# A change to a kernel

A Trainium2 kernel in raw Bass. Each change is traced through the code before it is run; then its result is given, and at the end why.

## The inputs

From the reference program:

~~~python
kernel_name = 'mk_decoder_postln_d2_seqx_r4_c6d460'
~~~

The reference program's inputs, by name, type and shape:

~~~text
x: float32 [4, 512, 512]
ctx_1024: float32 [4, 512, 256]
L0_attn_q_w: float32 [512, 512]
L0_attn_q_b: float32 [512]
L0_attn_k_w: float32 [512, 512]
L0_attn_k_b: float32 [512]
L0_attn_v_w: float32 [512, 512]
L0_attn_v_b: float32 [512]
L0_attn_o_w: float32 [512, 512]
L0_attn_o_b: float32 [512]
L0_xattn_in_proj_w: float32 [512, 256]
L0_xattn_conv_w: float32 [512, 1, 4]
L0_xattn_conv_b: float32 [512]
L0_xattn_x_proj_w: float32 [48, 512]
L0_xattn_dt_proj_w: float32 [512, 16]
L0_xattn_dt_proj_b: float32 [512]
L0_xattn_A_log: float32 [512, 16]
L0_xattn_D: float32 [512]
L0_ffn_w_fc: float32 [1280, 512]
L0_ffn_w_proj: float32 [512, 1280]
L1_attn_weight_qkv: float32 [768, 512]
L1_attn_weight_proj: float32 [512, 512]
L1_xattn_Wq: float32 [512, 2048]
L1_xattn_Wk: float32 [256, 2048]
L1_xattn_Wv: float32 [256, 2048]
L1_xattn_Wo: float32 [2048, 512]
L1_xattn_gq: float32 [128]
L1_xattn_gk: float32 [128]
L1_ffn_lut: float32 [16]
L1_ffn_gate_idx: int32 [1376, 512]
L1_ffn_up_idx: int32 [1376, 512]
L1_ffn_down_idx: int32 [512, 1376]
~~~

## The kernel

This version passes the check below. Parts that the changes do not touch are left out, as marked.

~~~python
from contextlib import ExitStack
import numpy as np
import concourse.bass as bass
from concourse import mybir
F32 = mybir.dt.float32
F32R = mybir.dt.float32r
I32 = mybir.dt.int32
U32 = mybir.dt.uint32
ALU = mybir.AluOpType
ACT = mybir.ActivationFunctionType
AX = mybir.AxisListType
P = 128
B, S, D = 4, 512, 512
KD = D // P
NT = S // P
# ... lines 16 to 26 left out
XH, XD = 16, 128
# ... lines 28 to 43 left out
START = 1
STORED0 = 16
def after(c, per, k):
    return c * per + k
# ... lines 48 to 59 left out
def build(nc, io, stages=5):
# ... lines 61 to 66 left out
    with ExitStack() as ctx:
# ... lines 68 to 205 left out
        def hold(eng):
            eng.sem_inc(passed, 1)
        def ln_first(dve, T, k, free, psum, x, scalar=None):
# ... lines 209 to 211 left out
            else:
                dve.scalar_tensor_tensor(rsum[:, k, :], psum, scalar, x, ALU.mult, ALU.add)\
# ... lines 214 to 217 left out
            hold(dve)
            dve.bn_aggr(mv[:, k, :], st6[:, k, 0:6]).then_inc(ln_moments, 1)
        def ln_pool(pool, T, k):
            pool.wait_ge(ln_moments, START + T + 1)
            hold(pool)
# ... lines 223 to 225 left out
        def ln_last(dve, T, k, dst):
            dve.wait_ge(ln_rstd, START + T + 1)
            dve.tensor_scalar(dst, rsum[:, k, :], mv[:, k, 0:1], rstd[:, k, 0:1],
                              ALU.subtract, ALU.mult).then_inc(ln_out, 1)
# ... lines 230 to 322 left out
        p4 = s4("p4", [P, NT, S])
        w_hi3 = Space(nc, s4.at)("w_hi3", [P, 2, D], F32R); w_lo3 = Space(nc, s4.at + 2 * 4 * D)("w_lo3", [P, 2, D], F32R)
        pT = s4("pT", [P, NT, S])
        sm4 = s4("sm4", [P, 16])
# ... lines 327 to 351 left out
        rs_ready = sem("rs_ready"); p_ready = sem("p_ready")
# ... lines 353 to 381 left out
        def _(sp):
# ... lines 383 to 415 left out
            for c in range(B):
# ... lines 417 to 424 left out
                hold(sp)
# ... lines 426 to 571 left out
        def _(pe):
# ... lines 573 to 828 left out
            if stages >= 4:
# ... lines 830 to 912 left out
                def turn_weights(c, hh):
                    pe.wait_ge(p_ready, START + after(c, 4 * XH, 4 * hh + 4))
                    for k in range(NT):
                        d = bank4(c, "pT", hh, k)
                        for t in range(NT):
                            m = pe.transpose(d[:, t * P:(t + 1) * P], p4[:, t, k * P:(k + 1) * P], ident[:, :])
# ... lines 919 to 1038 left out
        def _(act):
# ... lines 1040 to 1259 left out
            if stages >= 4:
                act.wait_ge(stage_loaded[3], START + L0[3])
                for c in range(B):
                    for p in (c % 2,):
# ... lines 1264 to 1286 left out
                        def exps(hh):
                            for t in range(NT):
                                act.wait_ge(nmax_ready, START + after(c, 4 * XH, 4 * hh + t + 1))
                                act.activation(p4[:, t, :], bank[4 + t][:, :], ACT.Exp, bias=sm4[:, 4 + t:5 + t],
                                               scale=rq[:, hh % 2, 1, t:t + 1], accum_out=sm4[:, 8 + t:9 + t]).then_inc(p_exp, 1)
# ... lines 1292 to 1369 left out
            if stages >= 5:
# ... lines 1371 to 1373 left out
                act.wait_ge(p_ready, START + B * 4 * XH)
# ... lines 1375 to 1418 left out
        def _(dve):
# ... lines 1420 to 1436 left out
            dve.tensor_scalar(A[:, :, :], A[:, :, :], -1.0, None, ALU.mult).then_inc(A_neg, 1)
            dve.tensor_scalar(qbn[:, :], qb[:, :], -1.0, None, ALU.mult).then_inc(A_neg, 1)
# ... lines 1439 to 1441 left out
            def conv(c, et):
                d, free = full("in", c, et)
                dve.wait_ge(du_ready, START + after(c, KI, 0))
                dve.tensor_scalar(u[:, et, :], d[:, :], cw[:, et, KW - 1:KW], None, ALU.mult).then_inc(conv_step, 1)
                for j in range(KW - 2, -1, -1):
                    late = KW - 1 - j
                    dve.wait_ge(conv_step, START + after(c, 3 * KI, 3 * et + late))
                    dve.scalar_tensor_tensor(u[:, et, late:], d[:, 0:S - late], cw[:, et, j:j + 1], u[:, et, late:],
                                             ALU.mult, ALU.add).then_inc(conv_step if j else free, 1)
# ... lines 1451 to 1471 left out
            def unit(c, U):
# ... lines 1473 to 1476 left out
                for n in range(2):
                    dve.wait_ge(dA_ready, START + 2 * G + n + 1)
                    dve.tensor_tensor_scan(h[:, s, n, :], bank[2 + n][:, :], h[:, s, n, :], 0.0,
                                           ALU.mult, ALU.add).then_inc(scanned, 1)
# ... lines 1481 to 1483 left out
                dve.tensor_tensor(h[:, s, :, :], h[:, s, :, :], Cb[:, w % 2, :, :], ALU.mult).then_inc(hC_ready, 1)
            def key_value(c, g):
                d, free = full("kv", c, g // 3)
                a = g % 3 * (P + 2)
                dve.tensor_tensor(kvb[:, g, :], d[:, a:a + P], blockmask[:, :], ALU.mult).then_inc(kv_masked, 1)
                m = dve.tensor_tensor(ksb[:, g, :], hmask[:, g, :], d[:, a + P:a + P + 1].to_broadcast([P, H0]), ALU.mult)
# ... lines 1490 to 1497 left out
            def attended(c, g):
                d, free = full("at", c, g)
                dve.wait_ge(*FREED["spread", c, g])
                dve.tensor_tensor(er[:, g // 2, g % 2, :], d[:, :], er[:, g // 2, g % 2, :], ALU.mult).then_inc(free, 1)
# ... lines 1502 to 1507 left out
            def gated(c):
                for et in range(KI):
                    dve.wait_ge(y_added, START + after(c, NU, NU - KI + et + 1))
                    dve.wait_ge(silu_ready, START + after(c, 2, et // 2 + 1))
                    dve.tensor_tensor(yacc[:, et, :], bank[4 + et][:, :], yacc[:, et, :], ALU.mult).then_inc(y_gated, 1)
# ... lines 1513 to 1523 left out
            dve.tensor_scalar(parts[:, 0:1], parts[:, 0:1], -1.0, None, ALU.mult).then_inc(parts_set, 1)
            for j in range(3):
                dve.tensor_scalar(pick[:, j, :], ones[0:6, :], parts[:, 1 + j:2 + j], None, ALU.mult)
            for et in range(KI):
                dve.tensor_scalar(diagD[:, et, :], ident[:, :], Dc[:, et:et + 1], None, ALU.mult).then_inc(D_ready, 1)
            dve.wait_ge(parts_set, START + 3)
            dve.wait_ge(rows_hi, START + 1)
            dve.scalar_tensor_tensor(rows[:, :], rows[:, :], parts[:, 0:1], rows_in[0:6, :], ALU.mult, ALU.add).then_inc(rows_ready, 1)
# ... lines 1532 to 1593 left out
            if stages >= 2:
# ... lines 1595 to 1599 left out
                dve.tensor_scalar(am[:, 1, 0:2], bank[6][:, 0:2], 1.0 / (D * F0), 1e-5, ALU.mult, ALU.max).then_inc(thr_set, 1)
                dve.wait_ge(thr_set, START + 1)
                dve.tensor_scalar(am[:, 1, 2:4], am[:, 1, 0:2], 0.7, None, ALU.mult).then_inc(thr_set, 1)
                dve.wait_ge(thr_set, START + 2)
                dve.tensor_scalar(am[:, 0, 2:4], am[:, 1, 2:4], -1.0, None, ALU.mult).then_inc(thr_set, 1)
# ... lines 1605 to 1615 left out
                for c in range(B):
                    for p in (c % 2,):
# ... lines 1618 to 1620 left out
                        for f in range(KF0):
                            dve.wait_ge(a_done, START + A0[1] + after(c, PER_A[1], 4 + f + 1))
                            dve.wait_ge(h_ready, START + after(c, KF0, max(0, f - 1)))
                            dve.tensor_tensor(h2[:, f % 2, :], hr[:, f % 2, :], hr[:, f % 2, :], ALU.mult).then_inc(h2_ready, 1)
# ... lines 1625 to 1632 left out
            if stages >= 3:
                dve.wait_ge(stage_loaded[2], START + L0[2])
                for c in range(B):
                    for p in (c % 2,):
# ... lines 1637 to 1653 left out
                        def attend(c, b):
# ... lines 1655 to 1660 left out
                            dve.tensor_tensor(s, s, r.rearrange("p (n a) -> p n a", a=1).to_broadcast([P, H0, b + 1]),
                                              ALU.mult).then_inc(p3_ready, 1)
# ... lines 1663 to 1666 left out
                            dve.tensor_tensor(dst, weight(b, 0), part(c, 0, (QPK + 1) * HD, 1).to_broadcast([P, KVH, QPK, HD]), ALU.mult)\
# ... lines 1668 to 1708 left out
            if stages >= 4:
                dve.wait_ge(stage_loaded[3], START + L0[3])
                dve.tensor_tensor(g2[:, 2:3], g2[:, 0:1], g2[:, 1:2], ALU.mult).then_inc(g2_ready, 1)
# ... lines 1712 to 1728 left out
                def choose(s, m, other, n, done):
                    dve.wait_ge(lut_step, START + 19 * n + done)
                    hold(dve)
# ... lines 1732 to 1763 left out
                        dve.wait_ge(w_rounded, START + KD + k + 1)
                        dve.tensor_tensor(wu_lo[:, k, :], wu[:, k, :], wu_hi[:, k, :], ALU.subtract).then_inc(up_split, 1)
                def y_rest(c):
                    for k in range(KD):
                        dve.wait_ge(a_done, START + A0[4] + after(c, PER_A[4], k + 1))
                        dve.tensor_tensor(y_lo[:, k, :], bank[k][:, :], y_hi[:, k, :], ALU.subtract).then_inc(y_split, 1)
                for c in range(B):
                    for p in (c % 2,):
                        def key_norms(c, g, tiles):
                            for t in tiles:
                                n = 4 * g + t
                                dve.wait_ge(a_done, evicted4(c, "k", g, t))
                                dve.wait_ge(k_sum, START + after(c, 16, max(0, n - 1)))
                                dve.wait_ge(ln_out, START + T0[3] + after(c if g else max(0, c - 1), 4, 0))
                                dve.tensor_tensor(rsum[:, t % 2, :], kt4[:, t, :], kt4[:, t, :], ALU.mult).then_inc(k_square, 1)
                                dve.wait_ge(k_square, START + after(c, 16, n + 1))
                                dve.tensor_reduce(kss[:, t, :], rsum[:, t % 2, :].rearrange("p (n d) -> p n d", d=XD), AX.X, ALU.add)\
                                    .then_inc(k_sum, 1)
                                dve.wait_ge(k_sum, START + after(c, 16, n + 1))
                                dve.tensor_scalar(kss[:, t, :], kss[:, t, :], 1.0 / XD, LN_EPS, ALU.mult, ALU.add).then_inc(k_mean, 1)
                        def key_scale(c, g):
                            for t in range(NT):
                                dve.wait_ge(k_pow, START + after(c, 16, 4 * g + t + 1))
                                v = kt4[:, t, :].rearrange("p (n d) -> p n d", d=XD)
                                dve.tensor_tensor(v, v, kss[:, t, :].rearrange("p (n a) -> p n a", a=1).to_broadcast([P, 4, XD]),
                                                  ALU.mult).then_inc(k_scaled, 1)
                        def query_mean(c, hh):
                            dve.wait_ge(rq_full, START + after(c, XH, hh + 1))
                            dve.wait_ge(p_exp, START + after(c, 4 * XH, max(0, 4 * hh - 4)))
                            dve.tensor_scalar(rq[:, hh % 2, 0, :], bank[3][:, 0:4], 1.0 / XD, LN_EPS, ALU.mult, ALU.add).then_inc(rq_raw, 1)
                        def q_rest(c, hh):
                            dve.wait_ge(a_done, evicted4(c, "q", hh))
                            dve.tensor_tensor(q_lo[:, :], bank[TILES4[c, "q", hh] % 3][:, :], q_hi[:, :], ALU.subtract).then_inc(q_split, 1)
                        def k_rest(c, hh):
                            dve.wait_ge(k_rounded, START + after(c, XH, hh + 1))
                            dve.tensor_tensor(k_lo[:, :], kr[:, :], k_hi[:, :], ALU.subtract).then_inc(k_split, 1)
                        def wxq_rest(n):
                            dve.wait_ge(wxq_rounded, START + n + 1)
                            dve.tensor_tensor(wxq_lo[:, n % 2, :, :], wxq[:, n % 2, :, :], wxq_hi[:, n % 2, :, :], ALU.subtract).then_inc(wxq_split, 1)
                        def wxk_rest(n):
                            dve.wait_ge(wxk_rounded, START + n + 1)
                            dve.tensor_tensor(wxk_lo, wxk[:, :, :], wxk_hi, ALU.subtract).then_inc(wxk_split, 1)
                        def wxv_rest(n):
                            dve.wait_ge(wxv_rounded, START + n + 1)
                            dve.tensor_tensor(wxv_lo, wxv[:, :, :], wxv_hi, ALU.subtract).then_inc(wxv_split, 1)
                        def ctx_rest(n):
                            dve.wait_ge(ctx_rounded, START + n + 1)
                            dve.tensor_tensor(ctx_lo[:, :, :], ctx4[:, :, :], ctx_hi[:, :, :], ALU.subtract).then_inc(ctx_split, 1)
                        def x3_rest(c, ks):
                            for k in ks:
                                dve.wait_ge(a_done, evicted4(c, "x", k))
                                dve.tensor_tensor(x_lo3[:, k, :], bank[TILES4[c, "x", k] % 3][:, :], x_hi3[:, k, :], ALU.subtract).then_inc(x3_split, 1)
                        def out_rest(hh):
                            dve.wait_ge(o_rounded, START + after(c, XH, hh + 1))
                            dve.tensor_tensor(o_lo3[:, hh % 2, :], oT[:, hh, :], o_hi3[:, hh % 2, :], ALU.subtract)
                            dve.tensor_tensor(w_lo3[:, hh % 2, :], woh[:, hh % 2, :], w_hi3[:, hh % 2, :], ALU.subtract).then_inc(o_split, 1)
                        if c == 0:
                            ctx_rest(0)
                            wxk_rest(0)
                            wxv_rest(0)
                            wxq_rest(0)
                            wxq_rest(1)
                            key_norms(0, 0, range(NT))
                            x3_rest(0, range(KD))
                            key_scale(0, 0)
                            q_rest(0, 0)
                            k_rest(0, 0)
                            query_mean(0, 0)
                        for hh in range(XH):
                            for t in range(NT):
                                n = 4 * hh + t
                                dve.wait_ge(v_full, START + V0[3] + after(c, PER_V[3], n + 1))
                                dve.tensor_reduce(sm4[:, t:t + 1], bank[4 + t][:, :], AX.X, ALU.max).then_inc(max_ready, 1)
                                if t == 0:
                                    dve.wait_ge(rq_pow, START + after(c, XH, hh + 1))
                                dve.wait_ge(max_ready, START + after(c, 4 * XH, n + 1))
                                dve.scalar_tensor_tensor(sm4[:, 4 + t:5 + t], sm4[:, t:t + 1], -1.0, rq[:, hh % 2, 1, t:t + 1],
                                                         ALU.mult, ALU.mult).then_inc(nmax_ready, 1)
                            if hh % 4 == 3 and hh < XH - 1:
                                key_scale(c, hh // 4 + 1)
# ... lines 1844 to 1852 stand in the diff
                            if hh % 4 == 0:
                                masks(n)
                            if hh % 4 == 2 and two:
                                second_pair(n + 1)
                            if hh + 1 < XH:
                                k_rest(c, hh + 1)
                                query_mean(c, hh + 1)
                            if hh % 4 == 0:
                                first_pair(n)
                                second_pair(n)
                            if hh % 4 == 1:
                                third_pair(n)
                                fourth_pair(n)
                            if hh % 4 == 1 and two:
                                masks(n + 1)
                                first_pair(n + 1)
                            if hh % 4 == 2 and two:
                                third_pair(n + 1)
                            if hh % 4 == 3 and two:
                                fourth_pair(n + 1)
                            if c == 0 and hh % 4 == 0 and hh // 4 + 1 < GROUPS:
                                wxv_rest(hh // 4 + 1)
                            if c == 0 and hh % 4 == 1 and hh // 4 + 1 < GROUPS:
                                wxk_rest(hh // 4 + 1)
                            if c == 0 and hh + 2 < XH:
                                wxq_rest(hh + 2)
                            if hh % 4 == 2 and hh // 4 < 3:
                                key_norms(c, hh // 4 + 1, range(NT))
                            if hh == 12 and c + 1 < B:
                                ctx_rest(c + 1)
                        if c < B - 1:
                            n = FIRST[c] + sum(LUTS[c])
                            for hh in range(XH):
                                out_rest(hh)
                                if hh == 1:
                                    x3_rest(c + 1, (0, 1))
                                if hh == 2:
                                    x3_rest(c + 1, (2, 3))
                                if 3 <= hh < 7:
                                    key_norms(c + 1, 0, (hh - 3,))
                                if hh == 7:
                                    masks(n)
                                if hh == 8:
                                    key_scale(c + 1, 0)
                                if hh == 9:
                                    first_pair(n)
                                if hh == 10:
                                    second_pair(n)
                                if hh == 11:
                                    q_rest(c + 1, 0)
                                if hh == 12:
                                    third_pair(n)
                                if hh == 13:
                                    k_rest(c + 1, 0)
                                    query_mean(c + 1, 0)
                                if hh == 14:
                                    fourth_pair(n)
                        if c == B - 1 and stages >= 5:
                            split_weights()
                            dve.wait_ge(v_full, START + V0[4])
                            y_rest(0)
                        dve.wait_ge(stored, STORED0 + 48 * B + 16 * c)
                        norms(3, c, lambda t: bank[4 + t][:, :], lambda t: xc[:, p, t, :], lambda t: xo[:, t, :], 0, 4 * XH)
            if stages >= 5:
                for c in range(B):
                    for p in (c % 2,):
                        for f, f0, fw in tiles(F1):
                            dve.wait_ge(a_done, START + A0[4] + after(c, PER_A[4], 4 + f + 1))
                            dve.wait_ge(v_full, START + V0[4] + after(c, PER_V[4], f + 1))
                            dve.tensor_tensor(h5[0:fw, f % 2, :], bank[2 + f % 2][0:fw, :], sg[0:fw, f % 2, :], ALU.mult).then_inc(h5_ready, 1)
                            if c == 0:
                                dve.wait_ge(down_rounded, START + f + 1)
                                dve.tensor_tensor(wdn_lo[0:fw, f, :], wdn[0:fw, f, :], wdn_hi[0:fw, f, :], ALU.subtract)\
                                    .then_inc(down_split, 1)
                            dve.wait_ge(h5_rounded, START + after(c, KF1, f + 1))
                            dve.tensor_tensor(h5_lo[0:fw, f % HR5, :], h5[0:fw, f % 2, :], h5_hi[0:fw, f % HR5, :], ALU.subtract)\
                                .then_inc(h5_split, 1)
                        if c + 1 < B:
                            y_rest(c + 1)
                        dve.wait_ge(stored, STORED0 + 64 * B + 16 * c)
                        norms(4, c, lambda t: bank[4 + t][:, :], lambda t: xc[:, p, t, :], lambda t: xo[:, t, :], 0, KF1)
        @block.gpsimd
        def _(pool):
# ... lines 1936 to 1944 left out
            def inputs(c, et):
                pool.wait_ge(dt_ready, START + after(c, 2, et // 2 + 1))
                pool.wait_ge(u_ready, START + after(c, KI, KI))
                if c:
                    pool.wait_ge(dBu_ready, START + c * NU - KI + et + 1)
                pool.tensor_tensor(du[:, et, :], dt[:, c % 2, et, :], u[:, et, :], ALU.mult).then_inc(du_ready, 1)
            def input_of(c, U):
                w, et = unit_of(U)
                G, W = c * NU + U, c * NW + w
                if et == 0:
                    pool.wait_ge(b_loaded[w % 2], START + 16 * (W // 2 + 1))
                if w == 0:
                    pool.wait_ge(du_ready, START + after(c, KI, et + 1))
                pool.wait_ge(y_added, START + max(0, G - HR + 1))
                pool.wait_ge(hC_ready, START + max(0, G - 2))
                pool.tensor_tensor(h[:, G % HR, :, :], du[:, et:et + 1, :].to_broadcast([P, 2, S]),
                                   Bb[:, w % 2, :, :], ALU.mult).then_inc(dBu_ready, 1)
            for et in range(KI):
                inputs(0, et)
            for c in range(B):
                for U in range(NU):
                    if U in (29, 30, 31):
                        ln_pool(pool, after(c, 8, U - 29), (U - 29) % 2)
                    if U == 0 and c:
                        ln_pool(pool, after(c - 1, 8, 3), 1)
                    if U in (4, 6) and c:
                        ln_pool(pool, after(c - 1, 8, U), 0)
                        ln_pool(pool, after(c - 1, 8, U + 1), 1)
                    if U == 8 and c:
                        store_chunk(0, c - 1)
                    input_of(c, U)
                if c + 1 < B:
                    for et in range(KI):
                        inputs(c + 1, et)
            for t in range(3, 8):
                ln_pool(pool, after(B - 1, 8, t), t % 2)
            store_chunk(0, B - 1)
            def scores_of(c, b):
                for a in range(b + 1):
                    m = pairs_to(b) + a
                    if a == 0:
                        pool.wait_ge(a_done, START + A0[2] + TILES3["qkv", c, b, 1] + 1)
                    pool.wait_ge(sc_ready, START + after(c, PAIRS, max(0, m - 1)))
                    pool.tensor_tensor(prod[:, m % 2, :, :, :], part(c, b, 0, QPK),
                                       part(c, a, QPK * HD, 1).to_broadcast([P, KVH, QPK, HD]), ALU.mult).then_inc(pr_ready, 1)
            def values_of(c, b):
                for a in range(1, b + 1):
                    m = adds_to(b) + a - 1
                    pool.wait_ge(p3_ready, START + after(c, B, b + 1))
                    pool.wait_ge(at_added, START + after(c, ADDS, max(0, m - 1)))
                    pool.tensor_tensor(pv[:, m % 2, :, :, :], weight(b, a),
                                       part(c, a, (QPK + 1) * HD, 1).to_broadcast([P, KVH, QPK, HD]), ALU.mult).then_inc(pv_ready, 1)
            def attention(c):
                if c == 0:
                    scores_of(0, 0)
                    scores_of(0, 1)
                    scores_of(0, 2)
                    values_of(0, 1)
                values_of(c, 2)
                scores_of(c, 3)
                ln_pool(pool, T0[2] + after(c, PER_T[2], 0), 0)
                values_of(c, 3)
                if c + 1 < B:
                    scores_of(c + 1, 0)
                ln_pool(pool, T0[2] + after(c, PER_T[2], 1), 1)
                if c + 1 < B:
                    scores_of(c + 1, 1)
                ln_pool(pool, T0[2] + after(c, PER_T[2], 2), 0)
                if c + 1 < B:
                    values_of(c + 1, 1)
                    scores_of(c + 1, 2)
                ln_pool(pool, T0[2] + after(c, PER_T[2], 3), 1)
                store_chunk(2, c)
            def key_rms(c, g):
                for t in range(NT):
                    pool.wait_ge(k_mean, START + after(c, 16, 4 * g + t + 1))
                    pool.tensor_tensor(kss[:, t, :], kss[:, t, :], mhalf[:, 0:4], ALU.pow).then_inc(k_pow, 1)
            def query_rms(c, hh):
                r = rq[:, hh % 2]
                pool.wait_ge(rq_raw, START + after(c, XH, hh + 1))
                pool.tensor_tensor(r[:, 0, :], r[:, 0, :], mhalf[:, 0:4], ALU.pow).then_inc(rq_one, 1)
# ... lines 2026 to 2031 stand in the diff
                    query_rms(0, 0)
# ... lines 2033 to 2038 stand in the diff
                    key_rms(c + 1, 0)
                    query_rms(c + 1, 0)
                for t in range(NT):
                    ln_pool(pool, T0[3] + after(c, PER_T[3], t), t % 2)
                store_chunk(3, c)
            for n in range(1, min(stages, 5)):
                if n == 2:
                    for c in range(B):
                        attention(c)
                    continue
                if n == 3:
                    for c in range(B):
                        cross(c)
                    continue
                with pool.Fori(0, B // 2) as i:
                    for p in range(2):
                        c = 2 * i + p
                        for t in range(NT):
                            ln_pool(pool, T0[n] + after(c, PER_T[n], t), t % 2)
                        store_chunk(n, c)
def kernel(**inp):
    import concourse.bacc as bacc
    from concourse.bass_utils import run_bass_kernel_spmd
    def arr(name, *shape):
        a = np.asarray(inp[name])
        return a.reshape(shape) if shape else a
    turned = {"wq": "L0_attn_q_w", "wk": "L0_attn_k_w", "wv": "L0_attn_v_w", "wo": "L0_attn_o_w",
              "w_in": "L0_xattn_in_proj_w", "w_xp": "L0_xattn_x_proj_w", "w_dt": "L0_xattn_dt_proj_w",
              "w_fc": "L0_ffn_w_fc", "w_proj": "L0_ffn_w_proj", "wqkv": "L1_attn_weight_qkv", "wpr": "L1_attn_weight_proj"}
    plain = {"x": "x", "q_b": "L0_attn_q_b", "k_b": "L0_attn_k_b", "v_b": "L0_attn_v_b", "o_b": "L0_attn_o_b",
             "conv_b": "L0_xattn_conv_b", "dt_b": "L0_xattn_dt_proj_b", "D": "L0_xattn_D", "A_log": "L0_xattn_A_log",
             "Wq": "L1_xattn_Wq", "Wk": "L1_xattn_Wk", "Wv": "L1_xattn_Wv", "Wo": "L1_xattn_Wo",
             "gq": "L1_xattn_gq", "gk": "L1_xattn_gk", "lut": "L1_ffn_lut"}
    host = {k: arr(v).T for k, v in turned.items()} | {k: arr(v) for k, v in plain.items()}
    for k in ("q_b", "conv_b", "dt_b", "D"):
        host[k] = host[k].reshape(KD, P).T
    for k in ("gq", "gk"):
        host[k] = host[k].reshape(P, 1)
    host["ctxT"] = arr("ctx_1024").transpose(0, 2, 1)
    host["conv_w"] = arr("L0_xattn_conv_w", DI, KW)
    host["idx"] = np.concatenate([arr(f"L1_ffn_{n}_idx").T.reshape(-1) for n in ("gate", "up", "down")]).reshape(UNITS, P, UL)
    head = np.arange(P) // HD
    host["c_ident"] = np.eye(P, dtype=np.float32)
    host["c_block"] = (head[:, None] == head[None, :]).astype(np.float32)
    host["c_hmask"] = (4 * np.arange(4)[None, :, None] + head[:, None, None] == np.arange(H0)[None, None, :]).astype(np.float32)
    host["c_hexp"] = (np.arange(H0)[:, None] == np.arange(D)[None, :] // HD).astype(np.float32)
    nc = bacc.Bacc("TRN2", target_bir_lowering=False, num_devices=1)
    host = {k: np.ascontiguousarray(v) for k, v in host.items()}
    io = {k: nc.dram_tensor(f"in_{k}", v.shape, mybir.dt.from_np(v.dtype), kind="ExternalInput").ap() for k, v in host.items()}
    io["out"] = nc.dram_tensor("out_x", [B, S, D], F32, kind="ExternalOutput").ap()
    build(nc, io)
    r = run_bass_kernel_spmd(nc, [{f"in_{k}": v for k, v in host.items()}], core_ids=[0])
    return r.results[0]["out_x"]
~~~

## The check

Each version is built for the chip and then run in the instruction-level simulator with its race detector on. The run must end, and the outputs must be finite and agree with the reference within bounds. A version can fail by a data race, a semaphore race, a deadlock, NaN or inf, wrong values, a read of memory that it has not written, or a refusal by the build. The simulator fills memory that was never written with NaN and refuses most reads of bytes that still belong to an earlier tile.

## Change 1, to the kernel above

~~~diff
--- before.py
+++ after.py
@@ -1844,9 +1844,8 @@
                             for t in range(NT):
                                 n = 4 * hh + t
                                 dve.wait_ge(p_exp, START + after(c, 4 * XH, n + 1))
+                                dve.wait_ge(p_ready, START + after(c, 4 * XH, max(0, n - 3)))
                                 dve.reciprocal(sm4[:, 12 + t:13 + t], sm4[:, 8 + t:9 + t]).then_inc(rs_ready, 1)
-                                dve.wait_ge(rs_ready, START + after(c, 4 * XH, n + 1))
-                                dve.tensor_scalar(p4[:, t, :], p4[:, t, :], sm4[:, 12 + t:13 + t], None, ALU.mult).then_inc(p_ready, 1)
                             g, n, two = hh // 4, FIRST[c] + sum(LUTS[c][:hh // 4]), LUTS[c][hh // 4] == 2
                             if hh + 1 < XH:
                                 q_rest(c, hh + 1)
@@ -2026,6 +2025,11 @@
                 pool.wait_ge(rq_one, START + after(c, XH, hh + 1))
                 hold(pool)
                 pool.tensor_scalar(r[:, 1, :], r[:, 0, :], float(XD) ** -0.5, None, ALU.mult).then_inc(rq_pow, 1)
+            def scale_weights(c, hh):
+                for t in range(NT):
+                    pool.wait_ge(rs_ready, START + after(c, 4 * XH, 4 * hh + t + 1))
+                    hold(pool)
+                    pool.tensor_scalar(p4[:, t, :], p4[:, t, :], sm4[:, 12 + t:13 + t], None, ALU.mult).then_inc(p_ready, 1)
             def cross(c):
                 if c == 0:
                     key_rms(0, 0)
@@ -2033,6 +2037,7 @@
                 for hh in range(XH):
                     if hh:
                         query_rms(c, hh)
+                    scale_weights(c, hh)
                     if hh % 4 == 3 and hh < XH - 1:
                         key_rms(c, hh // 4 + 1)
                 if c + 1 < B:
~~~

### Trace

1. Hunk one (vector, the loop over t after the score loop): it removes `dve.wait_ge(rs_ready, START + after(c, 4 * XH, n + 1))` and the `tensor_scalar` on `p4[:, t, :]` that incremented `p_ready`; it adds `dve.wait_ge(p_ready, START + after(c, 4 * XH, max(0, n - 3)))` ahead of the reciprocal into `sm4[:, 12 + t]`. Hunk two (gpsimd): new `scale_weights(c, hh)`, waiting on `rs_ready`, then multiplying `p4[:, t, :]` by `sm4[:, 12 + t:13 + t]` and incrementing `p_ready`. Hunk three: `cross` calls `scale_weights(c, hh)` after `query_rms(c, hh)` and before `key_rms`.

2. Operands. `p4 = s4("p4", [P, NT, S])` and `sm4 = s4("sm4", [P, 16])` come from the same allocator as SBUF operands that are not in `bank`. The gpsimd engine may not touch PSUM; neither operand is PSUM. A pointer scalar in a gpsimd `tensor_scalar` with None as second scalar: the neighbouring `pool.tensor_scalar(r[:, 1, :], r[:, 0, :], float(XD) ** -0.5, None, ALU.mult)` has the form with an immediate. Shapes are [128,512] and [128,1] fp32, on equal partitions. Nothing printed refuses it.

3. Counts. `rs_ready` rises once per (c, hh, t), as before. Tile n waits for START + 64c + n + 1. For c=0, hh=0, t=0 that is 2; the reciprocal supplies it. `p_ready` again gets 64 per c; its waits `4 * hh + 4` in `turn_weights` and `B * 4 * XH` on act keep their meaning. START = 1 is presumably raised by setup in left-out lines; the existing waits on both semaphores use the same offset.

4. Does the reader of `p4` see exp's write? `p_exp` orders act before the reciprocal on vector, and `rs_ready` orders the reciprocal before pool. The chain is transitive: the reciprocal starts after `p_exp` reached n+1, so pool follows exp n. Closed by `dve.wait_ge(p_exp, ...n + 1))`.

5. Is `sm4[:, 12 + t]` overwritten early? The reciprocal for n rewrites the column that pool reads for n−4. The new wait is `p_ready >= START + 64c + max(0, n−3)`. At n=4 it asks for one increment, tile 0 done; at n=63, 60, tiles 0..59 including 59. At c=1, n=0..3 it asks for 64, all of the previous chunk. Exact.

6. Is `p4` overwritten by the next exp while pool reads? exps for hh+1 must follow the transposes of hh, which read `p4` after `p_ready`. The printed `exps` waits only on `nmax_ready`; lines 1264 to 1286 and callers are left out. Previously the vector's in-order multiply preceded the next nmax operations; was the overwrite of tile t by exp n+4 guarded only through `nmax_ready`? PE's transposes of `p4` always needed protection separately, since PE ran after `p_ready` while vector went on. Scores for hh+1 on `bank[4 + t]` come from PE, with `v_full` gating the max. Whether PE issues hh+1's scores before or after `turn_weights(c, hh)` is in unseen lines. If before, act needs a wait on `pT`'s eviction, also on act or unseen. A race on exp versus transpose would have existed already, and exp after that transpose is after `p_ready` for all four tiles. So the transposes order pool's work too.

7. Act's accumulator in `sm4[:, 8 + t]` is read by the reciprocal on vector only, as before; unchanged.

8. Removed order: did other vector instructions rely on the multiply? The next readers of `p4` use `p_ready`. Stage 5's act wait on `p_ready` covers the final value. `w_hi3` is at `s4.at` after `p4`: `Space(nc, s4.at)` placed right after `p4`, so it aliases what follows, `pT`, not `p4`. `split_weights` at stage 5 runs on vector when c == B−1; its targets are unseen, but it is followed only by waits on `v_full`. Vector's `out_rest` writes `w_lo3` in `pT` space, which PE's context products guard.

9. Deadlock. Pool order: `query_rms(c, hh)`, `scale_weights(c, hh)`, `key_rms`. Vector order for hh: maxima needing `rq_pow` hh+1, then `key_scale(c, hh // 4 + 1)` at hh=3 needing `k_pow`, before the reciprocals of hh=3. `key_scale` at hh=3 waits for `k_pow` START + 16c + 4·1 + t + 1, so it needs `key_rms(c, 1)`. Pool issues that after `scale_weights(c, 3)`, which waits `rs_ready` for n=12.

10. Those reciprocals sit after `if hh % 4 == 3 and hh < XH - 1: key_scale(c, hh // 4 + 1)` in vector's queue: the key scale precedes line 1844. Vector waits for `k_pow`, pool waits for `rs_ready`; pool cannot reach `key_rms`. The only printed `k_pow` increment for group 1 is that `key_rms(0, 1)`. The earlier `key_rms` was reached right after `query_rms(c, 3)`, needing only hh=2's `query_mean`. So the cycle closes at c=0, hh=3.

11. Finding: a circular wait on every schedule at head 3 of the first chunk. Vector should stop in `key_scale(0, 1)` and pool in `scale_weights(0, 3)`; forecast a deadlock.

Verdict before the run: it deadlocks (chance of passing: 3 in 100).

### Result

The version deadlocked.

~~~text
DeadlockException: Deadlock detected!
simulate(): machine quiescent with 22 timeline(s) still parked — deadlock:
  core 0 I-14280: parked on SemWait { wait: SyncWait { sync_type: semaphore, id: 112, ant_name: Some("a_full"), wait_mode: sem_ge_imm, wait_value: Some(166), wait_reg: None }, receive_overhead_ns: 8 }
  core 0 I-19803: parked on SemWait { wait: SyncWait { sync_type: semaphore, id: 230, ant_name: Some("k_pow"), wait_mode: sem_ge_imm, wait_value: Some(6), wait_reg: None }, receive_overhead_ns: 7 }
[cut]
~~~

## Trying a fix

Steps 9 and 10 found it: `k_pow` parked at 6 is START + 4·1 + 0 + 1, `key_scale(0, 1)` at its first tile. The message is cut before any pool wait; `a_full` at 166 is likely downstream. Calling `key_rms` before `scale_weights` keeps the multiply on pool.

~~~diff
--- before.py
+++ after.py
@@ -2038,7 +2038,7 @@
                     if hh:
                         query_rms(c, hh)
-                    scale_weights(c, hh)
                     if hh % 4 == 3 and hh < XH - 1:
                         key_rms(c, hh // 4 + 1)
+                    scale_weights(c, hh)
                 if c + 1 < B:
                     key_rms(c + 1, 0)
~~~

`key_rms(c, 1)` then needs only `k_mean` from `key_norms`, which vector issues at the end of head 2, so `key_scale` gets its counts and the reciprocals of head 3 follow. Heads 7 and 11 close the same way, and no semaphore total changes. The remaining risk is a race: the next exp into `p4` must follow the transposes, likely by a wait in left-out lines. A pass is expected. Chance of passing: 85 in 100.

The patched version passed the check.

The run confirms that this order ends and gives values within bounds; the patched version was not run on a chip. The patch cures the cycle and keeps the multiply on pool. It delays nothing that could have run at heads 3, 7 and 11: the reciprocals of those heads follow `key_scale`, which needs the counts of `key_rms`, so the multiply could not start before `key_rms` in any case. The forecast's wait between transposes and the next exp was a guess at left-out lines. No other printed place needs mending.

## Why change 1 failed

The rule is queue order: the PSUM page of the Trainium skill calls the VectorE and GpSimdE queues strict FIFO, so neither can pass its parked wait to issue what the other needs. Before the change the multiply followed its reciprocal on vector, and `cross` on pool had no wait on `rs_ready`. A chip would hang as well, since the debugging page of the Trainium skill names unsatisfiable semaphore waits as a cause of hangs; no chip run was made.

The trace in hindsight. The trace's forecast of a deadlock was right, and steps 9 and 10 decided it. Two statements do not match the printed code. Step 8 says that `split_weights` is followed only by waits on `v_full`; in fact one wait on `v_full` follows, then `y_rest(0)` waits on `a_done`, and a wait on `stored` comes next. Step 5 calls its wait exact, but at c=1, n=0 it asks for 64 increments in the previous chunk where 61 would do, which is safe but stricter than needed. Steps 6 and 8 rested on left-out lines: the order of the transposes against the next exps, the targets of `split_weights`, and the guard on the `pT` space. The patched version keeps `scale_weights` on pool and the `max(0, n - 3)` wait, so its pass supports the closings of steps 2 to 6 in the simulator.

To carry over. When work moves from one engine's queue to another's, list what each queue issues before and after the new wait, and check that the waited-for producer is not itself held behind an instruction which the waiting engine has yet to serve.
